# A change to a kernel

A Trainium2 kernel in raw Bass. Each change is traced through the code before it is run; then its result is given, and at the end why.

## The inputs

From the reference program:

~~~python
kernel_name = 'mk_metaformer_d1_conv_nchw512_d042e2'
~~~

The reference program's inputs, by name, type and shape:

~~~text
x: float32 [8, 512, 32, 32]
L0_conv_Wq: float32 [512, 512]
L0_conv_bq: float32 [512]
L0_conv_Wk: float32 [512, 512]
L0_conv_bk: float32 [512]
L0_conv_Wv: float32 [512, 512]
L0_conv_bv: float32 [512]
L0_conv_Wo: float32 [512, 512]
L0_conv_bo: float32 [512]
L0_ffn_gate_weight: float32 [512, 16]
L0_ffn_w1: float32 [16, 512, 512]
L0_ffn_b1: float32 [16, 512]
L0_ffn_w2: float32 [16, 512, 512]
L0_ffn_b2: float32 [16, 512]
~~~

## The kernel

This version passes the check below. Parts that the changes do not touch are left out, as marked.

~~~python
from contextlib import ExitStack
import concourse.bass as bass
from concourse import mybir
F32 = mybir.dt.float32
F32R = mybir.dt.float32r
U32 = mybir.dt.uint32
ACT = mybir.ActivationFunctionType
ALU = mybir.AluOpType
AX = mybir.AxisListType
P = 128
B, C, N = 8, 512, 1024
NT = N // P
KC = C // P
H, D = 8, 64
PAIRS = H // 2
E, FF = 16, 512
CAP = N // E * 2
EPS1, EPS2 = 1e-6, 1e-5
UP = 2 * NT
UNITS = PAIRS * UP
BLOCKS = UNITS // 2
QC = 2 * P
RING = NT + PAIRS * 4 + 2 * UNITS
def ring_norm(i):
    return i
def ring_proj(p, r):
    return NT + 4 * p + (2 * (UP * p - 2) if p else 0) + r
def ring_probs(u, c):
    return NT + 4 * min(PAIRS, (u + 2) // UP + 1) + 2 * u + c
def split_weights_dram(nc):
    wqk = nc.dram_tensor("wqk_split", [PAIRS, P, 4, KC, P], F32).ap()
    wv = nc.dram_tensor("wv_split", [P, 2, KC, C], F32).ap()
    return wqk, wv
EARLY_AT = [50, 52, 54, 55, 57, 59]
EARLY_BLOCK = [24, 25, 26, 26, 27, 28]
WRAP = [("norm", 0), ("root", 0), ("t", 4), ("norm", 1), ("n2", 0), ("t", 5), ("norm", 2), ("n2", 1),
# ... lines 37 to 39 left out
RES_TILES = {5: [6, 7], 26: [0, 1], 27: [2], 28: [3, 4], 29: [5]}
HEAD_UNITS = NT
HEAD_BLOCKS = NT // 2
NORMS = H - 1 + HEAD_BLOCKS
def attention(nc, x, wT, b_row, b_col, gate, out, n2_dram, aff_dram, ident):
    wqk_dram, wv_dram = split_weights_dram(nc)
    rinv_rows = nc.dram_tensor("rinv_rows", [H - 1, N], F32).ap()
    with ExitStack() as ctx:
        def sb(name, shape, dt=F32):
            return ctx.enter_context(nc.sbuf_tensor(name, shape, dt))
        def sem(name):
            return ctx.enter_context(nc.semaphore(name))
        wqk = sb("wqk", [P, 4, KC, P], F32R)
        wo = sb("wo", [P, 2, KC, C], F32R)
        xt = sb("xt", [P, NT, C])
        nT = sb("nT", [P, 2, KC, N], F32R)
# ... lines 56 to 58 left out
        V = sb("V", [P, NT, PAIRS, 4, D], F32R)
        prob = sb("prob", [P, 2, N])
        tok = prob[:, :, :].rearrange("p a (s c) -> p (a s) c", c=C)
        PT = sb("PT", [P, 2, 2, NT, QC], F32R)
        w0 = PT[:, 0, 0, :, :].rearrange("p t q -> p (t q)").rearrange(
            "p (w k c) -> p w k c", w=4, k=KC)
        wv = PT[:, :, 1, :, :].rearrange("p h t q -> p h (t q)").rearrange(
            "p h (k c) -> p h k c", k=KC)
        oT = sb("oT", [P, KC, N])
        spare = sb("spare", [P, 2, C])
        def res(i):
            return oT[:, i // 2, (i % 2) * C:(i % 2) * C + C] if i < 6 else spare[:, i - 6, :]
        affT = oT[0:E, KC - 1, :]
        Rs = sb("Rs", [P, N])
        oHL = sb("oHL", [P, 2, QC])
        oS2 = sb("oS2", [P, 2, QC])
        n2T = Rs[:, :].rearrange("p (a k t) -> p a k t", a=2, k=KC)
        bv_bc = sb("bv_bc", [P, C])
        bo_bc = sb("bo_bc", [P, C])
        bqk = sb("bqk", [P, 2, KC])
# ... lines 79 to 91 left out
        aff = sb("aff", [P, NT, E])
        gmax = sb("gmax", [P, NT])
        gsum = sb("gsum", [P, NT])
        grec = sb("grec", [P, NT])
        unused = sb("unused", [P, 1])
        S = ctx.enter_context(nc.psum_tensor("S", [P, 2, N], F32))
        ring = ctx.enter_context(nc.psum_tensor("ring", [P, 2, 512], F32))
        O = ctx.enter_context(nc.psum_tensor("O", [P, 2, 512], F32))
        S4 = S[:, :, :].rearrange("p a (h n) -> p (a h) n", h=2)
        wv_raw_in = sem("wv_raw_in")
        wqk_raw_in = sem("wqk_raw_in")
# ... lines 103 to 131 left out
        ring_lo = sem("ring_lo")
        v_filled = sem("v_filled")
        v_sum = sem("v_sum")
# ... lines 135 to 141 left out
        pv_done = sem("pv_done")
        o_copied = sem("o_copied")
# ... lines 144 to 162 left out
        def all_images(engine, image):
            for b in range(B):
                image(b, b == B - 1)
        EARLY = 2 * (PAIRS - 1)
        QB = NT // 2
        PIECES = EARLY + QB
        def piece(j):
            if j < EARLY:
                return j // 2, slice(j % 2 * 512, j % 2 * 512 + 512)
            return PAIRS - 1, slice((j - EARLY) * QC, (j - EARLY) * QC + QC)
        def norms_of_piece(j):
            return 2 * (j // 2) + 2 if j < EARLY else H - 1 + (j - EARLY) + 1
        def staged(j, h):
            if j == 0:
                return kd[:, h, :, :].rearrange("p l n -> p (l n)")
            return qs[:, :, :].rearrange("p a n -> p (a n)") if h == 0 else wqk[:, :, :, :].rearrange(
                "p w k c -> p (w k c)")
        def flat(ap):
            return ap.rearrange("p a n -> p (a n)")
# ... lines 182 to 187 left out
            def load_x(j):
                for i in range(2):
                    sp.dma_start(xt[:, 4 * i:4 * i + 4, :],
                                 x[j, :, :].rearrange("(i p) c -> p i c", p=P)[:, 4 * i:4 * i + 4, :]
                                 ).then_inc(x_in[i], 16)
            def load_pair(p):
                sp.dma_start(wqk[:, :, :, :].bitcast(F32), wqk_dram[p]).then_inc(wqk_in, 16)
            def load_first_pair():
                sp.dma_start(w0.bitcast(F32), wqk_dram[0]).then_inc(w0_in, 16)
            def duplicate_k(j, p):
                for r in range(2):
                    sp.wait_ge(ring_lo, j * RING + ring_proj(p, r) + 1)
                    cols = slice(r * 512, r * 512 + 512)
                    for odd in range(2):
                        rows, other = slice(D * odd, D * odd + D), slice(D * (1 - odd), D * (1 - odd) + D)
                        sp.dma_start(kd[other, odd, :, cols].bitcast(F32),
                                     kd[rows, odd, :, cols].bitcast(F32)).then_inc(k_dup, 16)
# ... lines 205 to 237 left out
                def load_residual(k):
                    if k == 3:
                        sp.dma_start(spare[:, :, :], src[:, 6:8, :]).then_inc(res_in[k], 16)
                        return
                    sp.wait_ge(os_lo, b * PIECES + 2 * k + 2)
                    sp.dma_start(dst[:, k, :, :], src[:, 2 * k:2 * k + 2, :]).then_inc(res_in[k], 16)
                def spread_inverse(h):
                    row, units = rinv_rows[h:h + 1, :], slice(HEAD_UNITS * h, HEAD_UNITS * h + HEAD_UNITS)
                    odd = h % 2
                    sp.wait_ge(rinv_done, b * NORMS + h + 1)
                    sp.dma_start(row.rearrange("a (p u) -> p (a u)", p=P), rinv[:, units]).then_inc(rinv_out, 16)
                    sp.wait_ge(rinv_out, b * (16 * (H - 1)) + 16 * h + 16)
                    if h >= 2:
                        sp.wait_ge(o_norm, b * NORMS + h - 1)
                    sp.dma_start(Rs[D * odd:D * odd + D, :], row.broadcast_to([D, N])).then_inc(Rs_in[odd], 16)
# ... lines 253 to 289 left out
            def low_of_v(j):
                for i in range(NT):
                    pool.wait_ge(v_hi, j * NT + i + 1)
                    src = tok[:, i % 4, :].rearrange("p (a h d) -> p a h d", a=PAIRS, h=2)
                    nc.gpsimd.tensor_tensor(V[:, i, :, 1:3, :], src,
                                            V[:, i, :, 0:4:3, :].bitcast(F32), ALU.subtract).then_inc(v_lo, 1)
# ... lines 296 to 299 left out
                def low_of_output(j):
                    chunk, cols = piece(j)
                    pool.wait_ge(o_norm, b * NORMS + norms_of_piece(j))
                    pool.wait_ge(os_hi, b * PIECES + j + 1)
                    nc.gpsimd.tensor_tensor(oS[:, 1, chunk, cols], oT[:, chunk, cols],
                                            oS[:, 0, chunk, cols].bitcast(F32), ALU.subtract).then_inc(os_lo, 1)
                def add_bo(i):
                    pool.wait_ge(res_in[i // 2], b * 16 + 16)
                    nc.gpsimd.tensor_tensor(res(i), res(i), bo_bc[:, :], ALU.add).then_inc(xbo, 1)
                def tiles_added(m):
                    return sum(len(v) for k, v in RES_TILES.items() if k <= m)
                def pieces_split(m):
                    return sum(k - 2 < m for k in EARLY_BLOCK) + max(0, m - (BLOCKS - QB))
                def norms_made(m):
                    return m // HEAD_BLOCKS if m <= BLOCKS - HEAD_BLOCKS else H - 1 + m - (BLOCKS - HEAD_BLOCKS)
# ... lines 315 to 357 left out
        def _(act):
            def root(n, count, tiles):
                act.wait_ge(ve_done[n], count + 1)
                nc.scalar.activation(std[:, n, tiles], ve[:, n, tiles], ACT.Sqrt).then_inc(std_done[n], 1)
            def high_of_norm(j, i):
                k = ring_norm(i)
                act.wait_ge(ring_filled, j * RING + k + 1)
                nc.scalar.activation(nT[:, 0, :, i * P:(i + 1) * P],
                                     ring[:, k % 2, :].rearrange("p (k t) -> p k t", k=KC),
                                     ACT.Copy).then_inc(ring_hi, 1)
            def high_of_v(j, i):
                act.wait_ge(v_sum, j * NT + i + 1)
                src = tok[:, i % 4, :].rearrange("p (a h d) -> p a h d", a=PAIRS, h=2)
                nc.scalar.activation(V[:, i, :, 0:4:3, :], src, ACT.Copy).then_inc(v_hi, 1)
            def high_of_proj(j, p, r0=0, r1=4):
                for r in range(r0, r1):
                    k = ring_proj(p, r)
                    act.wait_ge(ring_filled, j * RING + k + 1)
                    cols = slice((r % 2) * 512, (r % 2) * 512 + 512)
                    for odd in range(2):
                        rows = slice(D * odd, D * odd + D)
                        dst = kd[rows, odd, 0, cols] if r < 2 else qs[rows, odd, cols]
                        nc.scalar.activation(dst, ring[rows, k % 2, :], ACT.Identity,
                                             bias=bqk[rows, 1 - r // 2, p:p + 1]).then_inc(ring_hi if odd else even_hi, 1)
            def exponentials(j, s):
                act.wait_ge(max_done, j * UNITS + s + 1)
                nc.scalar.activation(prob[:, s % 2, :], S[:, s % 2, :], ACT.Exp, bias=nmax[:, s:s + 1],
                                     accum_out=rsum[:, s:s + 1]).then_inc(exp_done, 1)
            def high_of_probs(j, u):
                for c in range(2):
                    k = ring_probs(u, c)
                    act.wait_ge(ring_filled, j * RING + k + 1)
                    if u // 2 >= 2 and u % 2 == 0 and c == 0:
                        act.wait_ge(pv_done, j * BLOCKS + u // 2 - 1)
                    nc.scalar.activation(PT[:, 0, u // 2 % 2, 4 * c:4 * c + 4, u % 2 * P:u % 2 * P + P],
                                         ring[:, k % 2, :].rearrange("p (m q) -> p m q", m=4),
                                         ACT.Copy).then_inc(ring_hi, 1)
            def high_of_weights(w):
                raw, hi, _, scale = splits[w]
                nc.scalar.activation(hi, raw, ACT.Copy, scale=scale).then_inc(w_hi, 1)
            act.wait_ge(ones_set, 1)
            nc.scalar.activation(unused[:, :], ones[:, 0:1], ACT.Sqrt)
# ... lines 400 to 423 left out
            def image(b, last):
                def high_of_output(j):
                    chunk, cols = piece(j)
                    act.wait_ge(o_norm, b * NORMS + norms_of_piece(j))
                    nc.scalar.activation(oS[:, 0, chunk, cols], oT[:, chunk, cols], ACT.Copy).then_inc(os_hi, 1)
                def copy_output(m):
                    act.wait_ge(pv_done, b * BLOCKS + m + 1)
                    if m >= BLOCKS - HEAD_BLOCKS:
                        cols = slice(m % HEAD_BLOCKS * QC, m % HEAD_BLOCKS * QC + QC)
                        nc.scalar.activation(Rs[D:2 * D, cols], O[D:2 * D, m % 2, QC:2 * QC], ACT.Copy)
                    if m >= 2:
                        act.wait_ge(o_sum, b * BLOCKS + m - 1)
                    nc.scalar.activation(oHL[:, m % 2, :], O[:, m % 2, 0:QC], ACT.Copy).then_inc(o_copied, 1)
                for s in range(3, UNITS + 1):
                    act.wait_ge(ring_filled, b * RING + ring_probs(s - 3, 1) + 1)
                    exponentials(b, s - 1)
                    if s < UNITS and s % UP == 0:
                        high_of_proj(b, s // UP)
                    if s >= 8 and s % 2 == 0:
                        copy_output((s - 8) // 2)
                    high_of_probs(b, s - 2)
                    if s in EARLY_AT:
                        high_of_output(EARLY_AT.index(s))
                high_of_probs(b, UNITS - 1)
                high_of_output(EARLY)
                copy_output(BLOCKS - 3)
                if not last:
                    root(0, b + 1, slice(0, NT))
                copy_output(BLOCKS - 2)
                high_of_output(EARLY + 1)
                copy_output(BLOCKS - 1)
                high_of_output(EARLY + 2)
# ... lines 456 to 465 left out
                    high_of_proj(b + 1, 0, 0, 3)
                def copy_logits(h):
                    act.wait_ge(logits, b * 2 + h + 1)
                    nc.scalar.activation(affT[:, 512 * h:512 * h + 512], O[0:E, h, :], ACT.Copy
                                         ).then_inc(logits_copied, 1)
                for i in range(NT):
                    if i == 2 and not last:
                        high_of_proj(b + 1, 0, 3, 4)
                    act.wait_ge(n2_filled, b * NT + i + 1)
                    nc.scalar.activation(n2T[:, i % 2, :, :], S4[:, 2 + i % 2, :].rearrange("p (k t) -> p k t", k=KC),
                                         ACT.Copy).then_inc(n2_copied, 1)
                    if i == 6:
                        copy_logits(0)
# ... lines 479 to 486 left out
                    high_of_probs(b + 1, 0)
                for i in range(2):
                    act.wait_ge(affT_filled, b * 2 + i + 1)
                    nc.scalar.activation(affT[:, 512 * i:512 * i + 512], O[0:E, 1 - i, :], ACT.Copy
                                         ).then_inc(affT_copied, 1)
            all_images(act, image)
        @block.vector
        def _(dve):
            def low_of_weights(w):
                raw, hi, lo, scale = splits[w]
                dve.wait_ge(w_hi, w + 1)
                nc.vector.scalar_tensor_tensor(out=lo, in0=raw, scalar=scale, in1=hi.bitcast(F32),
                                               op0=ALU.mult, op1=ALU.subtract).then_inc(w_lo, 1)
            def statistics(n, j, i, src):
                nc.vector.bn_stats(stats[:, n, i, :], src).then_inc(stats_done[n], 1)
            def variance(n, count, tiles, done, eps):
                dve.wait_ge(stats_done[n], done)
                dve.sem_inc(dve_passed, 1)
                for i in range(tiles.start, tiles.stop):
                    last_mv = nc.vector.bn_aggr(mv[:, n, i, :], stats[:, n, i, :])
                last_mv.then_inc(mv_done[n], 1)
                dve.wait_ge(mv_done[n], count + 1)
                nc.vector.tensor_scalar(ve[:, n, tiles], mv[:, n, tiles, 1], eps, None, ALU.add
                                        ).then_inc(ve_done[n], 1)
            def inverse_root(n, count, tiles):
# ... lines 512 to 518 left out
                dve.wait_ge(newton[n], count * 5 + 3)
                nc.vector.tensor_scalar(c, out_r, -0.5, 1.5, ALU.mult, ALU.add).then_inc(newton[n], 1)
                dve.wait_ge(newton[n], count * 5 + 4)
                nc.vector.tensor_tensor(out_r, a, c, ALU.mult).then_inc(newton[n], 1)
                dve.wait_ge(newton[n], count * 5 + 5)
            def normalise(n, i, tile):
                nc.vector.tensor_scalar(tile, tile, mv[:, n, i, 0:1], rstd[:, n, i:i + 1],
                                        ALU.subtract, ALU.mult).then_inc(norm_done[n], 1)
            def low_of_norm(j, i):
                k = ring_norm(i)
                dve.wait_ge(ring_hi, j * RING + k + 1)
                nc.vector.tensor_tensor(nT[:, 1, :, i * P:(i + 1) * P],
                                        ring[:, k % 2, :].rearrange("p (k t) -> p k t", k=KC),
                                        nT[:, 0, :, i * P:(i + 1) * P].bitcast(F32),
                                        ALU.subtract).then_inc(ring_lo, 1)
            def sum_of_v(j, i):
                dve.wait_ge(v_filled, j * NT + i + 1)
                if i >= 4:
                    dve.wait_ge(v_lo, j * NT + i - 3)
                nc.vector.tensor_tensor(tok[:, i % 4, :], O[:, i % 2, :], bv_bc[:, :], ALU.add).then_inc(v_sum, 1)
            def low_of_proj(j, p, beside=None):
                for r in range(4):
                    if beside is not None:
                        beside(r)
                    k = ring_proj(p, r)
                    cols = slice((r % 2) * 512, (r % 2) * 512 + 512)
                    for odd in range(2):
                        if odd:
                            dve.wait_ge(ring_hi, j * RING + k + 1)
                        else:
                            dve.wait_ge(even_hi, j * (4 * PAIRS) + 4 * p + r + 1)
                        rows, other = slice(D * odd, D * odd + D), slice(D * (1 - odd), D * (1 - odd) + D)
                        hi, lo = ((kd[rows, odd, 0, cols], kd[rows, odd, 1, cols]) if r < 2 else
                                  (qs[rows, odd, cols], qs[other, odd, cols]))
                        last_lo = nc.vector.scalar_tensor_tensor(
                            out=lo, in0=ring[rows, k % 2, :], scalar=bqk[rows, 1 - r // 2, p:p + 1],
                            in1=hi.bitcast(F32), op0=ALU.add, op1=ALU.subtract)
                    last_lo.then_inc(ring_lo, 1)
            def maximum(j, s):
                dve.wait_ge(s_filled, j * UNITS + s + 1)
                nc.vector.tensor_reduce(nmax[:, s:s + 1], S[:, s % 2, :], AX.X, ALU.max, negate=True
                                        ).then_inc(max_done, 1)
# ... lines 561 to 584 left out
            def image(b, last):
                def tile_t(i):
                    dve.wait_ge(y_filled, b * NT + i + 1)
                    dve.wait_ge(xbo, b * NT + (2 if i >= 6 else i + 3))
                    nc.vector.tensor_tensor(res(i), S4[:, i % 4, :], res(i), ALU.add).then_inc(t_done, 1)
                    dve.wait_ge(t_done, b * NT + i + 1)
                    statistics(1, b, i, res(i))
                for s in range(2, UNITS + 2):
                    if s < UNITS and s % UP == 0:
                        p = s // UP
                        def next_statistics(r):
                            i = 4 * (p - 1) + r
                            if r == 0:
                                dve.wait_ge(x_in[p - 1], b * 16 + 32)
                            statistics(0, b + 1, i, xt[:, i, :])
# ... lines 600 to 605 left out
                    for c in range(2):
                        k = ring_probs(u, c)
                        here = (u // 2 % 2, slice(4 * c, 4 * c + 4), slice(u % 2 * P, u % 2 * P + P))
                        dve.wait_ge(ring_hi, b * RING + k + 1)
                        nc.vector.tensor_tensor(PT[:, 1, here[0], here[1], here[2]],
                                                ring[:, k % 2, :].rearrange("p (m q) -> p m q", m=4),
                                                PT[:, 0, here[0], here[1], here[2]].bitcast(F32),
                                                ALU.subtract).then_inc(ring_lo, 1)
                        if c == 0 and s < UNITS and s % UP == 0:
                            maximum(b, s)
                    group = HEAD_UNITS if u < UNITS - HEAD_UNITS else 2
                    if u % group == group - 1:
                        units = slice(u + 1 - group, u + 1)
                        dve.wait_ge(exp_done, b * UNITS + u + 1)
                        nc.vector.reciprocal(rinv[:, units], rsum[:, units]).then_inc(rinv_done, 1)
                if not last:
# ... lines 622 to 649 left out
                    maximum(b + 1, 0)
                    maximum(b + 1, 1)
                dve.wait_ge(logits_turned, b + 1)
                lgp = O[:, 0, 0:NT * E].rearrange("p (i e) -> p i e", e=E)
                nc.vector.tensor_reduce(gmax[:, :], lgp, AX.X, ALU.max).then_inc(soft, 1)
                dve.wait_ge(soft, b * 5 + 1)
                nc.vector.tensor_tensor(lg[:, :, :], lgp, gmax[:, :].unsqueeze(2).broadcast_to([P, NT, E]),
                                        ALU.subtract).then_inc(soft, 1)
                dve.wait_ge(soft_exp, b + 1)
                nc.vector.tensor_reduce(gsum[:, :], lg[:, :, :], AX.X, ALU.add).then_inc(soft, 1)
                dve.wait_ge(soft, b * 5 + 3)
                nc.vector.reciprocal(grec[:, :], gsum[:, :]).then_inc(soft, 1)
# ... lines 662 to 666 left out
        def _(pe):
            def products(dst, pairs):
                for n, (l, r) in enumerate(pairs):
                    last_mm = nc.tensor.matmul(dst, l, r, start=(n == 0), stop=(n == len(pairs) - 1))
                return last_mm
            HL = [(0, 0), (0, 1), (1, 0)]
            def turn_norm(j, i, first):
                k = ring_norm(i)
                pe.wait_ge(norm_done[0], j * NT + i + 1)
                if not first or i >= 2:
                    pe.wait_ge(ring_lo, j * RING + k - 1)
                for c in range(KC):
                    last_t = nc.tensor.transpose(ring[:, k % 2, c * P:(c + 1) * P], xt[:, i, c * P:(c + 1) * P], ident)
                last_t.then_inc(ring_filled, 1)
            def project_v(j, i):
                pe.wait_ge(ring_lo, j * RING + ring_norm(i) + 1)
                if i >= 2:
                    pe.wait_ge(v_sum, j * NT + i - 1)
                products(O[:, i % 2, :], [(nT[:, l, c, i * P:(i + 1) * P], wv[:, w, c, :])
                                          for c in range(KC) for l, w in HL]).then_inc(v_filled, 1)
            def project_pair(j, p, r0=0, r1=4):
                w = wqk if p else w0
                if r0 == 0:
                    if p:
                        pe.wait_ge(wqk_in, j * (16 * (PAIRS - 1)) + 16 * p)
                    else:
                        pe.wait_ge(w0_in, j * 16 + 16)
                for r in range(r0, r1):
                    k = ring_proj(p, r)
                    pe.wait_ge(ring_lo, j * RING + k - 1)
                    products(ring[:, k % 2, :],
                             [(w[:, 2 * (1 - r // 2) + h, c, :], nT[:, l, c, (r % 2) * 512:(r % 2) * 512 + 512])
                              for c in range(KC) for h, l in HL]).then_inc(ring_filled, 1)
            def scores(j, s):
                odd, i = s // NT % 2, s % NT
                if s % UP == 0:
                    pe.wait_ge(ring_lo, j * RING + ring_proj(s // UP, 2) + 1)
                    pe.wait_ge(k_dup, j * (64 * PAIRS) + 64 * (s // UP) + 64)
                if s % UP == QB:
                    pe.wait_ge(ring_lo, j * RING + ring_proj(s // UP, 3) + 1)
                if s >= 2:
                    pe.wait_ge(exp_done, j * UNITS + s - 1)
                for m in range(2):
                    for l in range(2):
                        last_mm = nc.tensor.matmul(S[:, s % 2, 512 * m:512 * m + 512], qs[:, odd, i * P:(i + 1) * P],
                                                   kd[:, odd, l, 512 * m:512 * m + 512],
                                                   start=(l == 0), stop=(l == 1))
                last_mm.then_inc(s_filled, 1)
            def turn_probs(j, u, c):
                k = ring_probs(u, c)
                pe.wait_ge(exp_done, j * UNITS + u + 1)
                pe.wait_ge(ring_lo, j * RING + k - 1)
                for m in range(4):
                    last_t = nc.tensor.transpose(ring[:, k % 2, m * P:(m + 1) * P],
                                                 prob[:, u % 2, (4 * c + m) * P:(4 * c + m + 1) * P], ident)
                last_t.then_inc(ring_filled, 1)
            for i in range(NT):
                turn_norm(0, i, True)
# ... lines 725 to 737 left out
            def image(b, last):
                def product_with_v(m, part):
                    head = m // QB
                    if part == 0:
                        if m == 0:
                            pe.wait_ge(v_lo, b * NT + NT)
                        if m >= 2:
                            pe.wait_ge(o_copied, b * BLOCKS + m - 1)
                        pe.wait_ge(ring_lo, b * RING + ring_probs(2 * m + 1, 1) + 1)
                    for t in range(2 * part, 2 * part + 2):
                        for l in range(2):
                            last_mm = nc.tensor.matmul(
                                O[:, m % 2, 0:QC],
                                V[:, t, head // 2, 2 * (head % 2):2 * (head % 2) + 2, :].rearrange("p h d -> p (h d)"),
                                PT[:, l, m % 2, t, :],
                                start=(t + l == 0), stop=(t == NT - 1 and l == 1))
                    if part == 3 and m < BLOCKS - HEAD_BLOCKS:
                        last_mm.then_inc(pv_done, 1)
                def inverse_sums(m):
                    if m < BLOCKS - HEAD_BLOCKS:
                        return
                    pe.wait_ge(rinv_done, b * NORMS + H - 1 + m - (BLOCKS - HEAD_BLOCKS) + 1)
                    for j in range(2):
                        last_t = nc.tensor.transpose(O[:, m % 2, QC + j * P:QC + (j + 1) * P],
                                                     rinv[:, 2 * m + j:2 * m + j + 1].broadcast_to([P, P]), ident)
                    last_t.then_inc(pv_done, 1)
                def turn_and_multiply(u, m, half):
                    for c in range(2):
                        if m >= 0:
                            product_with_v(m, 2 * half + c)
                        turn_probs(b, u, c)
                    if m >= 0 and half == 1:
                        inverse_sums(m)
                def project_out(i, part):
                    if part == 0:
                        pe.wait_ge(os_lo, b * PIECES + EARLY)
                        if i < 4:
                            pe.wait_ge(exp_done, b * UNITS + UNITS - 1 + i // 2)
                        else:
                            pe.wait_ge(t_done, b * NT + i - 3)
                    else:
                        pe.wait_ge(os_lo, b * PIECES + EARLY + i // 2 + 1)
                    for c in range(KC - 1) if part == 0 else [KC - 1]:
                        for n, (l, w) in enumerate(HL):
                            last_mm = nc.tensor.matmul(S4[:, i % 4, :], oS[:, l, c, i * P:(i + 1) * P], wo[:, w, c, :],
                                                       start=(c + n == 0), stop=(c == KC - 1 and n == 2))
                    if part == 1:
                        last_mm.then_inc(y_filled, 1)
                for s in range(3, UNITS):
                    m, half = (s - 5) // 2, (s - 5) % 2
# ... lines 788 to 827 left out
                def turn_n2(i):
                    pe.wait_ge(norm_done[1], b * NT + i + 1)
                    if i >= 2:
                        pe.wait_ge(n2_copied, b * NT + i - 1)
                    for c in range(KC):
                        last_t = nc.tensor.transpose(S4[:, 2 + i % 2, c * P:(c + 1) * P],
                                                     res(i)[:, c * P:(c + 1) * P], ident)
                    last_t.then_inc(n2_filled, 1)
                if not last:
                    project_pair(b + 1, 0, 0, 3)
# ... lines 838 to 840 left out
                if last:
                    pe.wait_ge(o_copied, b * BLOCKS + BLOCKS)
                else:
                    project_pair(b + 1, 0, 3, 4)
                    pe.wait_ge(v_sum, b * NT + 2 * NT)
                for i in range(NT):
                    pe.wait_ge(n2_copied, b * NT + i + 1)
                    last_mm = products(O[0:E, i // 4, i % 4 * P:i % 4 * P + P],
                                       [(gate_sb[:, c, :], n2T[:, i % 2, c, :]) for c in range(KC)])
                    if i % 4 == 3:
                        last_mm.then_inc(logits, 1)
                    if i < NT - 2:
                        turn_n2(i + 2)
# ... lines 854 to 857 left out
                pe.wait_ge(logits_copied, b * 2 + 2)
                pe.sem_inc(pe_passed, 1)
                for i in range(NT):
                    last_t = nc.tensor.transpose(O[:, 0, i * E:(i + 1) * E], affT[:, i * P:(i + 1) * P],
                                                 ident[0:E, 0:E])
                last_t.then_inc(logits_turned, 1)
                if not last:
                    turn_probs(b + 1, 0, 0)
                    turn_probs(b + 1, 0, 1)
                    scores(b + 1, 2)
                pe.wait_ge(soft, b * 5 + 5)
                for h in range(2):
                    for i in range(4):
                        last_t = nc.tensor.transpose(O[0:E, 1 - h, i * P:(i + 1) * P], aff[:, 4 * h + i, :], ident)
                    last_t.then_inc(affT_filled, 1)
            all_images(pe, image)
def program(nc, out, x, wT, b_row, b_col, gate, w1, w2, b1, b2):
    n2 = nc.dram_tensor("n2_rows", [B, N, C], F32).ap()
    aff = nc.dram_tensor("affinities", [B, E, N], F32).ap()
    with ExitStack() as ctx:
        ident = ctx.enter_context(nc.sbuf_tensor("ident", [P, P], F32))
        idx = ctx.enter_context(nc.sbuf_tensor("idx", [P, E * B], U32))
        gates = ctx.enter_context(nc.sbuf_tensor("gates", [P, E * B], F32))
        ident_made = ctx.enter_context(nc.semaphore("ident_made"))
        with nc.Block() as block:
            @block.gpsimd
            def _(pool):
                nc.gpsimd.memset(ident[:, :], 0.0).then_inc(ident_made, 1)
                pool.wait_ge(ident_made, 1)
                nc.gpsimd.affine_select(out=ident[:, :], in_=ident[:, :], compare_op=ALU.not_equal, fill=1.0,
                                        base=0, pattern=[[-1, P]], channel_multiplier=1).then_inc(ident_made, 1)
                pool.wait_ge(ident_made, 2)
        attention(nc, x, wT, b_row, b_col, gate, out, n2, aff, ident[:, :])
        experts(nc, aff, w1, w2, b1, b2, out.rearrange("b n c -> (b n) c"), n2.rearrange("b n c -> (b n) c"),
                ident[:, :], idx[:, :], gates[:, :])
def experts(nc, aff_dram, w1, w2, b1, b2, out_rows, n2_rows, ident, idx, gates):
    STEPS = CAP // 8
    G = 4
    COLS = G * CAP
    with ExitStack() as ctx:
        def sb(name, shape, dt=F32):
            return ctx.enter_context(nc.sbuf_tensor(name, shape, dt))
        def sem(name):
            return ctx.enter_context(nc.semaphore(name))
# ... lines 902 to 919 left out
        xr = ctx.enter_context(nc.psum_tensor("xr", [P, 2, 512], F32))
        p1 = ctx.enter_context(nc.psum_tensor("p1", [P, 2, 512], F32))
        p2 = ctx.enter_context(nc.psum_tensor("p2", [P, 4, 512], F32))
# ... lines 923 to 947 left out
        WCH = 2 * KC
        def every_expert(engine, expert):
            expert(0, 0, False)
            expert(1, 1, False)
            with engine.Fori(1, E // 2 - 1) as twos:
                expert(2 * twos, 0, False)
                expert(2 * twos + 1, 1, False)
            expert(E - 2, 0, False)
            expert(E - 1, 1, True)
        def started(e, g, n):
            return type(e) is not int or e > 0 or g > 0 or n >= 0
        @block.sync
        def _(sp):
            def load(e, k):
                sp.dma_start(wraw[:, 0:KC, :], w1[e]).then_inc(w_in, 16)
                sp.dma_start(wraw[:, KC:2 * KC, :], w2[e]).then_inc(w_in, 16)
                sp.dma_start(b1s[:, k, :], b1[e]).then_inc(b12_in[k], 16)
                sp.dma_start(b2s[:, k, :], b2[e].broadcast_to([P, C])).then_inc(b12_in[k], 16)
# ... lines 966 to 978 left out
            def columns(e, k):
                nc.gpsimd.tensor_copy(idxc[:, k, :], idx[:, bass.ds(e * B, B)])
                nc.gpsimd.tensor_copy(gatec[:, k, :], gates[:, bass.ds(e * B, B)]).then_inc(cols_made, 1)
            def gather(k, g):
                for j in range(G):
                    pool.indirect_dma_start(
                        out=xg[:, g, j, :], out_offset=None, in_=n2_rows,
                        in_offset=bass.IndirectOffsetOnAxis(ap=idxc[:, k, G * g + j:G * g + j + 1], axis=0),
                    ).then_inc(gathered[g], 16)
            def scatter(e, k, g):
                for j in range(G):
                    pool.wait_ge(y_done, e * (2 * G) + G * g + j + 1)
                    if type(e) is not int or e > 0:
                        pool.wait_ge(added[G * g + j], e * 16)
                    pool.sem_inc(pool_passed2, 1)
                    pool.indirect_dma_start(
                        out=out_rows, out_offset=bass.IndirectOffsetOnAxis(ap=idxc[:, k, G * g + j:G * g + j + 1], axis=0),
                        in_=y[:, g, j, :], in_offset=None, compute_op=ALU.add,
                    ).then_inc(added[G * g + j], 16)
# ... lines 998 to 1027 left out
            def turn(v, g, j):
                act.wait_ge(xr_filled, v * G + j + 1)
                nc.scalar.activation(xT[:, g, 0, :, j * P:(j + 1) * P],
                                     xr[:, j % 2, :].rearrange("p (k t) -> p k t", k=KC),
                                     ACT.Copy).then_inc(xr_hi, 1)
# ... lines 1033 to 1063 left out
            def split_chunk(e, k, c):
                if c == 0:
                    dve.wait_ge(w_in, e * 32 + 32)
                nc.vector.tensor_copy(ws[:, k, 0, c, :], wraw[:, c, :]).then_inc(ws_hi, 1)
                dve.wait_ge(ws_hi, e * WCH + c + 1)
                nc.vector.tensor_tensor(ws[:, k, 1, c, :], wraw[:, c, :], ws[:, k, 0, c, :].bitcast(F32),
                                        ALU.subtract).then_inc(ws_lo, 1)
            def turn(v, g, j):
                dve.wait_ge(xr_hi, v * G + j + 1)
                nc.vector.tensor_tensor(xT[:, g, 1, :, j * P:(j + 1) * P],
                                        xr[:, j % 2, :].rearrange("p (k t) -> p k t", k=KC),
                                        xT[:, g, 0, :, j * P:(j + 1) * P].bitcast(F32),
                                        ALU.subtract).then_inc(xr_lo, 1)
# ... lines 1077 to 1132 left out
        def _(pe):
            HL = [(0, 0), (0, 1), (1, 0)]
            def products(dst, pairs):
                for n, (l, r) in enumerate(pairs):
                    last = nc.tensor.matmul(dst, l, r, start=(n == 0), stop=(n == len(pairs) - 1))
                return last
            def turn(e, v, g, j):
                if j == 0:
                    pe.wait_ge(gathered[g], e * (16 * G) + 16 * G)
                if type(v) is not int or v > 0 or j >= 2:
                    pe.wait_ge(xr_lo, v * G + j - 1)
                for c in range(KC):
                    last = nc.tensor.transpose(xr[:, j % 2, c * P:(c + 1) * P], xg[:, g, j, c * P:(c + 1) * P],
                                               ident)
                last.then_inc(xr_filled, 1)
# ... lines 1148 to 1180 left out
_OUT = "out_dram"
def kernel(**inputs):
# ... lines 1183 to 1187 left out
    def chunks(w):
        return w.reshape(*w.shape[:-2], KC, P, w.shape[-1]).swapaxes(-3, -2)
# ... lines 1190 to 1202 left out
    d = {k: nc.dram_tensor(k, v.shape, F32, kind="ExternalInput").ap() for k, v in arrays.items()}
    out = nc.dram_tensor(_OUT, (B, N, C), F32, kind="ExternalOutput").ap()
# ... lines 1205 to 1208 left out
~~~

## The check

Each version is built for the chip and then run in the instruction-level simulator with its race detector on. The run must end, and the outputs must be finite and agree with the reference within bounds. A version can fail by a data race, a semaphore race, a deadlock, NaN or inf, wrong values, a read of memory that it has not written, or a refusal by the build. The simulator fills memory that was never written with NaN and refuses most reads of bytes that still belong to an earlier tile. The race detector takes semaphore waits and drains, with what follows from them, as order. Queue order serves between TensorE's matmuls and transposes, except in the row-tile case below; on another engine it does not order a compute instruction's write after an earlier compute instruction's read, whatever the distance. It also counts as data races, when nothing orders them, two engines on one PSUM bank and 32-partition quadrant, reads included; two matmuls from different row tiles of one tiling mode into one bank and quadrant; and two Pool instructions in which different Q7 cores both read or both write the same 16 partitions, the cores being counted from each operand's start partition. A wait on an engine's compute instruction covers its earlier compute instructions. Most reads of SBUF or PSUM bytes last written under another tensor's name are refused, padding included.

## Change 1, to the kernel above

~~~diff
--- before.py
+++ after.py
@@ -27,6 +27,17 @@
     return NT + 4 * p + (2 * (UP * p - 2) if p else 0) + r
 def ring_probs(u, c):
     return NT + 4 * min(PAIRS, (u + 2) // UP + 1) + 2 * u + c
+def ring_slots():
+    narrow = ring_probs(3, 0), RING
+    slots, used, last_use = [], {}, []
+    for k in range(2 * RING):
+        i = k % RING
+        slot = (i - narrow[0]) % 3 if narrow[0] <= i < narrow[1] else i % 2
+        slots.append(slot)
+        last_use.append(used.get(slot, k) - RING)
+        used[slot] = k
+    return slots[RING:], last_use[RING:]
+SLOT, LAST_USE = ring_slots()
 def split_weights_dram(nc):
     wqk = nc.dram_tensor("wqk_split", [PAIRS, P, 4, KC, P], F32).ap()
     wv = nc.dram_tensor("wv_split", [P, 2, KC, C], F32).ap()
@@ -95,8 +106,10 @@
         grec = sb("grec", [P, NT])
         unused = sb("unused", [P, 1])
         S = ctx.enter_context(nc.psum_tensor("S", [P, 2, N], F32))
-        ring = ctx.enter_context(nc.psum_tensor("ring", [P, 2, 512], F32))
-        O = ctx.enter_context(nc.psum_tensor("O", [P, 2, 512], F32))
+        ring = ctx.enter_context(nc.psum_tensor("ring", [P, 3, 512], F32))
+        O = ctx.enter_context(nc.psum_tensor("O", [P, 2 * QC], F32))
+        def wide(i):
+            return O[:, :] if i == 0 else ring[:, 2, :]
         S4 = S[:, :, :].rearrange("p a (h n) -> p (a h) n", h=2)
         wv_raw_in = sem("wv_raw_in")
         wqk_raw_in = sem("wqk_raw_in")
@@ -363,7 +376,7 @@
                 k = ring_norm(i)
                 act.wait_ge(ring_filled, j * RING + k + 1)
                 nc.scalar.activation(nT[:, 0, :, i * P:(i + 1) * P],
-                                     ring[:, k % 2, :].rearrange("p (k t) -> p k t", k=KC),
+                                     ring[:, SLOT[k], :].rearrange("p (k t) -> p k t", k=KC),
                                      ACT.Copy).then_inc(ring_hi, 1)
             def high_of_v(j, i):
                 act.wait_ge(v_sum, j * NT + i + 1)
@@ -377,7 +390,7 @@
                     for odd in range(2):
                         rows = slice(D * odd, D * odd + D)
                         dst = kd[rows, odd, 0, cols] if r < 2 else qs[rows, odd, cols]
-                        nc.scalar.activation(dst, ring[rows, k % 2, :], ACT.Identity,
+                        nc.scalar.activation(dst, ring[rows, SLOT[k], :], ACT.Identity,
                                              bias=bqk[rows, 1 - r // 2, p:p + 1]).then_inc(ring_hi if odd else even_hi, 1)
             def exponentials(j, s):
                 act.wait_ge(max_done, j * UNITS + s + 1)
@@ -390,7 +403,7 @@
                     if u // 2 >= 2 and u % 2 == 0 and c == 0:
                         act.wait_ge(pv_done, j * BLOCKS + u // 2 - 1)
                     nc.scalar.activation(PT[:, 0, u // 2 % 2, 4 * c:4 * c + 4, u % 2 * P:u % 2 * P + P],
-                                         ring[:, k % 2, :].rearrange("p (m q) -> p m q", m=4),
+                                         ring[:, SLOT[k], :].rearrange("p (m q) -> p m q", m=4),
                                          ACT.Copy).then_inc(ring_hi, 1)
             def high_of_weights(w):
                 raw, hi, _, scale = splits[w]
@@ -430,26 +443,26 @@
                     act.wait_ge(pv_done, b * BLOCKS + m + 1)
                     if m >= BLOCKS - HEAD_BLOCKS:
                         cols = slice(m % HEAD_BLOCKS * QC, m % HEAD_BLOCKS * QC + QC)
-                        nc.scalar.activation(Rs[D:2 * D, cols], O[D:2 * D, m % 2, QC:2 * QC], ACT.Copy)
+                        nc.scalar.activation(Rs[D:2 * D, cols], O[D:2 * D, QC:2 * QC], ACT.Copy)
                     if m >= 2:
                         act.wait_ge(o_sum, b * BLOCKS + m - 1)
-                    nc.scalar.activation(oHL[:, m % 2, :], O[:, m % 2, 0:QC], ACT.Copy).then_inc(o_copied, 1)
+                    nc.scalar.activation(oHL[:, m % 2, :], O[:, 0:QC], ACT.Copy).then_inc(o_copied, 1)
                 for s in range(3, UNITS + 1):
                     act.wait_ge(ring_filled, b * RING + ring_probs(s - 3, 1) + 1)
                     exponentials(b, s - 1)
                     if s < UNITS and s % UP == 0:
                         high_of_proj(b, s // UP)
-                    if s >= 8 and s % 2 == 0:
-                        copy_output((s - 8) // 2)
+                    if s >= 7 and s % 2 == 1:
+                        copy_output((s - 7) // 2)
                     high_of_probs(b, s - 2)
                     if s in EARLY_AT:
                         high_of_output(EARLY_AT.index(s))
+                copy_output(BLOCKS - 3)
                 high_of_probs(b, UNITS - 1)
                 high_of_output(EARLY)
-                copy_output(BLOCKS - 3)
+                copy_output(BLOCKS - 2)
                 if not last:
                     root(0, b + 1, slice(0, NT))
-                copy_output(BLOCKS - 2)
                 high_of_output(EARLY + 1)
                 copy_output(BLOCKS - 1)
                 high_of_output(EARLY + 2)
@@ -466,7 +479,7 @@
                     high_of_proj(b + 1, 0, 0, 3)
                 def copy_logits(h):
                     act.wait_ge(logits, b * 2 + h + 1)
-                    nc.scalar.activation(affT[:, 512 * h:512 * h + 512], O[0:E, h, :], ACT.Copy
+                    nc.scalar.activation(affT[:, 512 * h:512 * h + 512], wide(h)[0:E, :], ACT.Copy
                                          ).then_inc(logits_copied, 1)
                 for i in range(NT):
                     if i == 2 and not last:
@@ -487,7 +500,7 @@
                     high_of_probs(b + 1, 0)
                 for i in range(2):
                     act.wait_ge(affT_filled, b * 2 + i + 1)
-                    nc.scalar.activation(affT[:, 512 * i:512 * i + 512], O[0:E, 1 - i, :], ACT.Copy
+                    nc.scalar.activation(affT[:, 512 * i:512 * i + 512], wide(1 - i)[0:E, :], ACT.Copy
                                          ).then_inc(affT_copied, 1)
             all_images(act, image)
         @block.vector
@@ -528,14 +541,14 @@
                 k = ring_norm(i)
                 dve.wait_ge(ring_hi, j * RING + k + 1)
                 nc.vector.tensor_tensor(nT[:, 1, :, i * P:(i + 1) * P],
-                                        ring[:, k % 2, :].rearrange("p (k t) -> p k t", k=KC),
+                                        ring[:, SLOT[k], :].rearrange("p (k t) -> p k t", k=KC),
                                         nT[:, 0, :, i * P:(i + 1) * P].bitcast(F32),
                                         ALU.subtract).then_inc(ring_lo, 1)
             def sum_of_v(j, i):
                 dve.wait_ge(v_filled, j * NT + i + 1)
                 if i >= 4:
                     dve.wait_ge(v_lo, j * NT + i - 3)
-                nc.vector.tensor_tensor(tok[:, i % 4, :], O[:, i % 2, :], bv_bc[:, :], ALU.add).then_inc(v_sum, 1)
+                nc.vector.tensor_tensor(tok[:, i % 4, :], wide(i % 2), bv_bc[:, :], ALU.add).then_inc(v_sum, 1)
             def low_of_proj(j, p, beside=None):
                 for r in range(4):
                     if beside is not None:
@@ -551,7 +564,7 @@
                         hi, lo = ((kd[rows, odd, 0, cols], kd[rows, odd, 1, cols]) if r < 2 else
                                   (qs[rows, odd, cols], qs[other, odd, cols]))
                         last_lo = nc.vector.scalar_tensor_tensor(
-                            out=lo, in0=ring[rows, k % 2, :], scalar=bqk[rows, 1 - r // 2, p:p + 1],
+                            out=lo, in0=ring[rows, SLOT[k], :], scalar=bqk[rows, 1 - r // 2, p:p + 1],
                             in1=hi.bitcast(F32), op0=ALU.add, op1=ALU.subtract)
                     last_lo.then_inc(ring_lo, 1)
             def maximum(j, s):
@@ -608,7 +621,7 @@
                         here = (u // 2 % 2, slice(4 * c, 4 * c + 4), slice(u % 2 * P, u % 2 * P + P))
                         dve.wait_ge(ring_hi, b * RING + k + 1)
                         nc.vector.tensor_tensor(PT[:, 1, here[0], here[1], here[2]],
-                                                ring[:, k % 2, :].rearrange("p (m q) -> p m q", m=4),
+                                                ring[:, SLOT[k], :].rearrange("p (m q) -> p m q", m=4),
                                                 PT[:, 0, here[0], here[1], here[2]].bitcast(F32),
                                                 ALU.subtract).then_inc(ring_lo, 1)
                         if c == 0 and s < UNITS and s % UP == 0:
@@ -650,7 +663,7 @@
                     maximum(b + 1, 0)
                     maximum(b + 1, 1)
                 dve.wait_ge(logits_turned, b + 1)
-                lgp = O[:, 0, 0:NT * E].rearrange("p (i e) -> p i e", e=E)
+                lgp = wide(0)[:, 0:NT * E].rearrange("p (i e) -> p i e", e=E)
                 nc.vector.tensor_reduce(gmax[:, :], lgp, AX.X, ALU.max).then_inc(soft, 1)
                 dve.wait_ge(soft, b * 5 + 1)
                 nc.vector.tensor_tensor(lg[:, :, :], lgp, gmax[:, :].unsqueeze(2).broadcast_to([P, NT, E]),
@@ -674,15 +687,15 @@
                 k = ring_norm(i)
                 pe.wait_ge(norm_done[0], j * NT + i + 1)
                 if not first or i >= 2:
-                    pe.wait_ge(ring_lo, j * RING + k - 1)
+                    pe.wait_ge(ring_lo, j * RING + LAST_USE[k] + 1)
                 for c in range(KC):
-                    last_t = nc.tensor.transpose(ring[:, k % 2, c * P:(c + 1) * P], xt[:, i, c * P:(c + 1) * P], ident)
+                    last_t = nc.tensor.transpose(ring[:, SLOT[k], c * P:(c + 1) * P], xt[:, i, c * P:(c + 1) * P], ident)
                 last_t.then_inc(ring_filled, 1)
             def project_v(j, i):
                 pe.wait_ge(ring_lo, j * RING + ring_norm(i) + 1)
                 if i >= 2:
                     pe.wait_ge(v_sum, j * NT + i - 1)
-                products(O[:, i % 2, :], [(nT[:, l, c, i * P:(i + 1) * P], wv[:, w, c, :])
+                products(wide(i % 2), [(nT[:, l, c, i * P:(i + 1) * P], wv[:, w, c, :])
                                           for c in range(KC) for l, w in HL]).then_inc(v_filled, 1)
             def project_pair(j, p, r0=0, r1=4):
                 w = wqk if p else w0
@@ -693,8 +706,9 @@
                         pe.wait_ge(w0_in, j * 16 + 16)
                 for r in range(r0, r1):
                     k = ring_proj(p, r)
-                    pe.wait_ge(ring_lo, j * RING + k - 1)
-                    products(ring[:, k % 2, :],
+                    if j * RING + LAST_USE[k] >= 0:
+                        pe.wait_ge(ring_lo, j * RING + LAST_USE[k] + 1)
+                    products(ring[:, SLOT[k], :],
                              [(w[:, 2 * (1 - r // 2) + h, c, :], nT[:, l, c, (r % 2) * 512:(r % 2) * 512 + 512])
                               for c in range(KC) for h, l in HL]).then_inc(ring_filled, 1)
             def scores(j, s):
@@ -715,9 +729,10 @@
             def turn_probs(j, u, c):
                 k = ring_probs(u, c)
                 pe.wait_ge(exp_done, j * UNITS + u + 1)
-                pe.wait_ge(ring_lo, j * RING + k - 1)
+                if j * RING + LAST_USE[k] >= 0:
+                    pe.wait_ge(ring_lo, j * RING + LAST_USE[k] + 1)
                 for m in range(4):
-                    last_t = nc.tensor.transpose(ring[:, k % 2, m * P:(m + 1) * P],
+                    last_t = nc.tensor.transpose(ring[:, SLOT[k], m * P:(m + 1) * P],
                                                  prob[:, u % 2, (4 * c + m) * P:(4 * c + m + 1) * P], ident)
                 last_t.then_inc(ring_filled, 1)
             for i in range(NT):
@@ -741,13 +756,13 @@
                     if part == 0:
                         if m == 0:
                             pe.wait_ge(v_lo, b * NT + NT)
-                        if m >= 2:
-                            pe.wait_ge(o_copied, b * BLOCKS + m - 1)
+                        if m >= 1:
+                            pe.wait_ge(o_copied, b * BLOCKS + m)
                         pe.wait_ge(ring_lo, b * RING + ring_probs(2 * m + 1, 1) + 1)
                     for t in range(2 * part, 2 * part + 2):
                         for l in range(2):
                             last_mm = nc.tensor.matmul(
-                                O[:, m % 2, 0:QC],
+                                O[:, 0:QC],
                                 V[:, t, head // 2, 2 * (head % 2):2 * (head % 2) + 2, :].rearrange("p h d -> p (h d)"),
                                 PT[:, l, m % 2, t, :],
                                 start=(t + l == 0), stop=(t == NT - 1 and l == 1))
@@ -758,14 +773,14 @@
                         return
                     pe.wait_ge(rinv_done, b * NORMS + H - 1 + m - (BLOCKS - HEAD_BLOCKS) + 1)
                     for j in range(2):
-                        last_t = nc.tensor.transpose(O[:, m % 2, QC + j * P:QC + (j + 1) * P],
+                        last_t = nc.tensor.transpose(O[:, QC + j * P:QC + (j + 1) * P],
                                                      rinv[:, 2 * m + j:2 * m + j + 1].broadcast_to([P, P]), ident)
                     last_t.then_inc(pv_done, 1)
                 def turn_and_multiply(u, m, half):
                     for c in range(2):
+                        turn_probs(b, u, c)
                         if m >= 0:
                             product_with_v(m, 2 * half + c)
-                        turn_probs(b, u, c)
                     if m >= 0 and half == 1:
                         inverse_sums(m)
                 def project_out(i, part):
@@ -845,7 +860,7 @@
                     pe.wait_ge(v_sum, b * NT + 2 * NT)
                 for i in range(NT):
                     pe.wait_ge(n2_copied, b * NT + i + 1)
-                    last_mm = products(O[0:E, i // 4, i % 4 * P:i % 4 * P + P],
+                    last_mm = products(wide(i // 4)[0:E, i % 4 * P:i % 4 * P + P],
                                        [(gate_sb[:, c, :], n2T[:, i % 2, c, :]) for c in range(KC)])
                     if i % 4 == 3:
                         last_mm.then_inc(logits, 1)
@@ -858,7 +873,7 @@
                 pe.wait_ge(logits_copied, b * 2 + 2)
                 pe.sem_inc(pe_passed, 1)
                 for i in range(NT):
-                    last_t = nc.tensor.transpose(O[:, 0, i * E:(i + 1) * E], affT[:, i * P:(i + 1) * P],
+                    last_t = nc.tensor.transpose(wide(0)[:, i * E:(i + 1) * E], affT[:, i * P:(i + 1) * P],
                                                  ident[0:E, 0:E])
                 last_t.then_inc(logits_turned, 1)
                 if not last:
@@ -868,7 +883,7 @@
                 pe.wait_ge(soft, b * 5 + 5)
                 for h in range(2):
                     for i in range(4):
-                        last_t = nc.tensor.transpose(O[0:E, 1 - h, i * P:(i + 1) * P], aff[:, 4 * h + i, :], ident)
+                        last_t = nc.tensor.transpose(wide(1 - h)[0:E, i * P:(i + 1) * P], aff[:, 4 * h + i, :], ident)
                     last_t.then_inc(affT_filled, 1)
             all_images(pe, image)
 def program(nc, out, x, wT, b_row, b_col, gate, w1, w2, b1, b2):
~~~

### Trace

1. Hunks in order.
- New `ring_slots()`, giving `SLOT` and `LAST_USE`: maps ring index to bank and names the previous user of that bank.
- PSUM: `ring` grows from 2 to 3 banks and `O` shrinks from 2 to 1; `wide(0)` is `O`, `wide(1)` is `ring[:, 2, :]`.
- ACT, DVE and PE ring accesses take `SLOT[k]`; PE ring waits take `LAST_USE[k] + 1`.
- ACT `copy_output` reads the single `O`, runs at odd s from 7, and the tail is reordered.
- Logits, affinities and V sums use `wide`.
- PE `product_with_v` waits on `o_copied` for block m-1; in `turn_and_multiply`, `turn_probs` now precedes each product part.

2. Space and tables. `S` has 4 banks, `ring` 3, and `O` has 2*256 = 512 fp32 = 1 bank: 8 in total. RING = 8+16+128 = 152. `ring_probs(3,0)` = 8+4+6 = 18, so 18..151 are taken modulo 3 and 0..17 modulo 2. Slots: 17→1, 18→0, 19→1, 20→2, 149→2, 150→0, 151→1. Second-round `LAST_USE`: 0→-2, 1→-1, 2→0, 8→6, 18→16, 19→17, 20→-3, 21→18, 151→148.

3. Are the ring waits right? Image 1, k=0: `152 - 2 + 1` = 151, meaning index 150 is finished by DVE. k=1 gives 152. Inside the rotation, k=45 waits for 43, the count that finishes index 42. DVE's `ring_lo` follows `ring_hi`, so both readers are done. For `low_of_proj` the increment sits on the odd half, which waited for `ring_hi` of the second ACT half, and that covers the even one. The first image skips only norms 0 and 1 and k=20, whose value is negative. The same-bank ring handoffs close.

4. k=20, `turn_probs(j,4,0)`, is the first ring write into bank 2 after `wide(1)` was used elsewhere. Does the -3 wait, or its absence in image 0, leave a reader open? The earlier readers are `sum_of_v(j,7)` on DVE, and ACT's copies of logits 1 and affinity half 0 in the previous image's tail. `turn_probs` first waits for `exp_done >= j*64 + 5`. That exponential waits for `max_done` of unit 4, which DVE issues after the V sums, and ACT issues it after the tail copies. A wait on an engine's compute instruction covers its earlier compute instructions. Closed by `pe.wait_ge(exp_done, j * UNITS + u + 1)`.

5. Does `project_v(b+1,1)` overwrite bank 2 while index 149 is read? It waits for `ring_lo` of norm 1 in the next image, well past 149. In the last image the logits write `wide(1)` at i=4; by then PE has passed product 31's wait on `ring_probs(63,1) + 1` = 152. Units 0 to 3 of the next image use only slots 0 and 1, so the affinity transposes into `wide(1)` are not crossed by `turn_probs(b+1,0,c)`. Closed.

6. Does `project_v(b+1,0)` overwrite `O` before `copy_output(31)`? Formerly bank 0 needed only copy 30, and project_v has no `o_copied` wait. Part of the wrap code is left out. The chain is in printed lines: project_v waits for `ring_lo` of norm 0, `low_of_norm` waits for `ring_hi`, and ring_hi for the next image can come from ACT only after its printed tail, which contains `copy_output(BLOCKS - 1)` and no norm before it. So the wait covers copy 31, both its read of `O[D:2D, QC:]` and its read of `O[:, 0:QC]`. Closed.

7. Main loop with one `O` bank. The left-out body is consistent with u = s-2, as ACT's indices show.
- Product 0 runs at PE s=5 and 6; `pv_done` becomes 1.
- ACT s=7 does exponential 6, then copy 0. PE s=7 turns (5,0), then product 1 waits for `o_copied >= 1`. Copy 0 needs only `pv_done` 1. No cycle.
- Middle: product m mostly starts at s=2m+5, and copy m-1 is at ACT s=2m+5. Its prior exponential 2m+4 needs scores from an earlier PE trip. Copy m-1 also needs `o_sum` of m-3, copied four ACT trips before; that spacing is unchanged.
- Product m parts 1 to 3 and `inverse_sums(m)` follow part 0's wait, and copy m waits for the final `pv_done`. PE and ACT never share the bank at once. `start` on product m+1 clears bits of a bank already evacuated.

8. Does turning first create a cycle through PT? `high_of_probs(2m)` waits for `pv_done >= m-1`, in most trips posted by product m-2 part 3, now after `turn_probs(2m,1)`. That turn waits for k-3, an entry before unit 2m's first half. At m=7, k=45 waits for index 42, projection r=2, which ACT evacuates before unit 14. DVE delays `maximum(16)` behind unit 14's first half, but PE needs only the projection low part to get through product 5. At the non-rotating start, k=17 waits for 15 and k=19 for 17, also earlier units. No cycle closes.

9. Tail. ACT s=63 does copy 28, whose `pv_done` comes at PE s=62. Then s=64 does exponential 63 and `high_of_probs(62)`, then copy 29. PE's turn (62,1), k=149, waits for index 146; product 29 finishes; turn (63,0), k=150, waits for 147; product 30 part 0 waits for copy 29; turn (63,1), k=151, waits for 148. Had copy 29 stayed after `high_of_probs(63)`, the two engines would block each other, but the moved call `copy_output(BLOCKS - 3)` comes first. Copy 30 precedes `root`; it needs `pv_done` 31 and `o_sum` of 28. Product 31 waits for copy 30. Whether the left-out PE tail interleaves next-image work between these is not visible; nothing printed makes copy 30 wait for `root`.

10. Copy 28 now writes `Rs[D:2D]` a trip earlier. Is head 5's normalisation done reading? ACT ran `high_of_output(4)` at s=57, which waits for `o_norm` count 6, heads 0 to 5. Closed. Copy m into `oHL[:, m % 2]` keeps its `o_sum` wait on m-2. Early pieces 2 to 5 are on ACT at s=54 to 59, before the copies whose sums may queue behind them on Pool.

11. V and router uses. project_v i waits for `v_sum` of i-2, the same `wide` bank. Logit copy 0 reads `O` while PE fills `wide(1)`, a different bank. `wide(0)` is retransposed only after `logits_copied` 2, and rewritten after `soft` 5. Next-image product 0 writes `O` after `ring_lo` of unit 1, whose ACT part follows the affinity copies. All slices have full width 512, and bank 2 is always read under the name `ring`.

12. Weighing: no certain fault appears. The riskiest new accesses are k=20 into the shared bank 2, closed by the `exp_done` wait, and product m reusing `O`, closed by `pe.wait_ge(o_copied, b * BLOCKS + m)`. Residual risk is a cycle in the left-out tail. The forecast is a pass.

Verdict before the run: it passes the check (chance of passing: 88 in 100).

### Result

The version passed the check. It also gave the right result on a Trainium2 chip.

## Why change 1 passed

A near version failed with a data race:

~~~text
PsumBankConflict: PSUM bank conflict (core 0): Activation READ(O) and the earlier PE WRITE(O) both use PSUM bank 7, partitions 0-31, and nothing orders them: the earlier instruction is PE instruction #296 and engine Activation is only synchronized with PE instructions through #280.
Prior Instruction I-14725 :  PE Matmult out=[dt.float32@O_set+256:[[512, 128], [1, 256]]] in=[dt.float32r@PT_set+7936:[[8192, 128], [1, 256]], dt.float32r@V_set+7168:[[8192, 128], [1, 128]]] start_tensor_calc=False stop_tensor_calc=True tile_size=(128, 128) tile_position=(0, 0)  update:S[pv_done]++1
[cut]
~~~

From that version to this one (the hunks that bear on the fault; 2 others are left out):

~~~diff
--- before.py
+++ after.py
@@ -108,7 +108,7 @@
         S = ctx.enter_context(nc.psum_tensor("S", [P, 2, N], F32))
         ring = ctx.enter_context(nc.psum_tensor("ring", [P, 3, 512], F32))
-        O = ctx.enter_context(nc.psum_tensor("O", [P, 2, QC], F32))
+        O = ctx.enter_context(nc.psum_tensor("O", [P, 2 * QC], F32))
         def wide(i):
-            return O[:, :, :].rearrange("p a q -> p (a q)") if i == 0 else ring[:, 2, :]
+            return O[:, :] if i == 0 else ring[:, 2, :]
         S4 = S[:, :, :].rearrange("p a (h n) -> p (a h) n", h=2)
         wv_raw_in = sem("wv_raw_in")
@@ -444,8 +444,8 @@
                     if m >= BLOCKS - HEAD_BLOCKS:
                         cols = slice(m % HEAD_BLOCKS * QC, m % HEAD_BLOCKS * QC + QC)
-                        nc.scalar.activation(Rs[D:2 * D, cols], ring[D:2 * D, 2, m % 2 * QC:m % 2 * QC + QC], ACT.Copy)
+                        nc.scalar.activation(Rs[D:2 * D, cols], O[D:2 * D, QC:2 * QC], ACT.Copy)
                     if m >= 2:
                         act.wait_ge(o_sum, b * BLOCKS + m - 1)
-                    nc.scalar.activation(oHL[:, m % 2, :], O[:, m % 2, :], ACT.Copy).then_inc(o_copied, 1)
+                    nc.scalar.activation(oHL[:, m % 2, :], O[:, 0:QC], ACT.Copy).then_inc(o_copied, 1)
                 for s in range(3, UNITS + 1):
                     act.wait_ge(ring_filled, b * RING + ring_probs(s - 3, 1) + 1)
@@ -453,15 +453,15 @@
                     if s < UNITS and s % UP == 0:
                         high_of_proj(b, s // UP)
-                    if s >= 8 and s % 2 == 0:
-                        copy_output((s - 8) // 2)
+                    if s >= 7 and s % 2 == 1:
+                        copy_output((s - 7) // 2)
                     high_of_probs(b, s - 2)
                     if s in EARLY_AT:
                         high_of_output(EARLY_AT.index(s))
+                copy_output(BLOCKS - 3)
                 high_of_probs(b, UNITS - 1)
                 high_of_output(EARLY)
-                copy_output(BLOCKS - 3)
+                copy_output(BLOCKS - 2)
                 if not last:
                     root(0, b + 1, slice(0, NT))
-                copy_output(BLOCKS - 2)
                 high_of_output(EARLY + 1)
                 copy_output(BLOCKS - 1)
@@ -757,11 +757,11 @@
                         if m == 0:
                             pe.wait_ge(v_lo, b * NT + NT)
-                        if m >= 2:
-                            pe.wait_ge(o_copied, b * BLOCKS + m - 1)
+                        if m >= 1:
+                            pe.wait_ge(o_copied, b * BLOCKS + m)
                         pe.wait_ge(ring_lo, b * RING + ring_probs(2 * m + 1, 1) + 1)
                     for t in range(2 * part, 2 * part + 2):
                         for l in range(2):
                             last_mm = nc.tensor.matmul(
-                                O[:, m % 2, :],
+                                O[:, 0:QC],
                                 V[:, t, head // 2, 2 * (head % 2):2 * (head % 2) + 2, :].rearrange("p h d -> p (h d)"),
                                 PT[:, l, m % 2, t, :],
~~~

The riskiest place is the single `O` bank. PE writes every head product there and ACT evacuates each one. `pe.wait_ge(o_copied, b * BLOCKS + m)` for `m >= 1` holds product m until copy m-1 has finished, and copy m waits for `pv_done` m+1, so the two alternate.

The near version put two `QC` halves (256 fp32 each) in one bank but still waited only for `o_copied` m-1 from `m >= 2`, so product m could run beside copy m-1 in the other half. The message shows this. The matmul at `O_set+256` with `pv_done` has `PT_set+7936` = 4096 + 2048 + 7*256 (l=1, odd m, t=7). `V_set+7168` = 7*1024 gives head 0, so m is 1 or 3. The ACT read is likely copy m-1. ACT was synchronized only through #280, 16 PE instructions before #296.

The rule comes from the check and the Trainium skill's PSUM page: two engines on one bank and quadrant conflict even in disjoint columns. In the passing kernel before the change, `O[:, m % 2, 0:QC]` put alternate products in separate banks, so the looser wait sufficed.

The earlier copies, `copy_output((s - 7) // 2)` and the moved tail calls, fit the tighter wait. The run passed in the simulator and gave the right result on the chip.

The trace in hindsight. Step 7 decided it: it pairs product m with copy m-1 in one bank and names the `o_copied` wait again in step 12. Step 11 is false in "All slices have full width 512": `wide(i // 4)[0:E, i % 4 * P:i % 4 * P + P]` is 128 columns wide, and `wide(0)[:, 0:NT * E]` is 128. The bank argument does not need it. Other numbers recount, among them k=20 with `LAST_USE` -3 and k=149 waiting for 146. Step 7 took PE's unit number from ACT's indices, and step 9 reconstructed the PE tail from left-out lines. The pass settles the doubt about a cycle there. Blocking with copy 29 left in its old place is not run.

To carry over. When a double-buffered PSUM tensor is packed into one bank, check that each producer write waits for the consumer's latest read of that bank, even in other columns, and that the consumer's copies come early enough for that tighter wait.
